# A change to a kernel

A Trainium2 kernel in Tile for eight cores. Each change is traced through the code before it is run; then its result is given, and at the end why.

## The inputs

From the reference program:

~~~python
kernel_name = 'mk_sandwich_d1_jaxref_r4_f5bb2b'
~~~

The reference program's inputs, by name, type and shape, before any split over the cores:

~~~text
L0_attn_x: bfloat16 [8, 512, 256]
L0_attn_Wqk_t: bfloat16 [256, 256]
L0_attn_Wv_t: bfloat16 [256, 256]
L0_attn_Wo_t: bfloat16 [256, 256]
L0_attn_tau_t: bfloat16 [16, 1, 1]
L0_attn_Wqk_c: bfloat16 [256, 256]
L0_attn_Wv_c: bfloat16 [256, 256]
L0_attn_Wo_c: bfloat16 [256, 256]
L0_attn_tau_c: bfloat16 [8, 1, 1]
L0_attn_ln1_w: bfloat16 [256]
L0_attn_ln1_b: bfloat16 [256]
L0_attn_ln2_w: bfloat16 [256]
L0_attn_ln2_b: bfloat16 [256]
L0_attn_gamma1: bfloat16 [256]
L0_attn_gamma2: bfloat16 [256]
L0_ffn_w_router: bfloat16 [256, 8]
L0_ffn_w1: bfloat16 [8, 256, 1024]
L0_ffn_b1: bfloat16 [8, 1024]
L0_ffn_w2: bfloat16 [8, 1024, 256]
L0_ffn_b2: bfloat16 [8, 256]
~~~

## The kernel

This version passes the check below. Parts that the changes do not touch are left out, as marked.

~~~python
import concourse.bass as bass
from concourse import mybir
from concourse.libnrt import TRN2_NUM_CORES_PER_NODE as NODE
from concourse.libnrt import PhysicalAddress, get_dma_mask_from_physical, logical_to_physical_core_id
BF = mybir.dt.bfloat16
F = mybir.dt.float32
U32 = mybir.dt.uint32
I16 = mybir.dt.int16
I32 = mybir.dt.int32
ET = mybir.EngineType
A = mybir.AluOpType
AF = mybir.ActivationFunctionType
X = mybir.AxisListType.X
EPS = 1e-5
NSB = 8
WHY = "counts of this core's 512 tokens, bounded by construction"
def phys(logical, node):
    return logical_to_physical_core_id(logical, node, trn_type="TRN2")
def mask(src, dst, node):
    return get_dma_mask_from_physical(phys(src, node), phys(dst, node))
def input_shard_spec():
    return {"L0_attn_x": (("core_a", "core_b", "hbm"), None, None)}
def kernel(tc, ins, outs):
    nc = tc.nc
    def behind(inst, prev):
        tc.add_manual_dep(inst.ins, prev.ins.name, mybir.DependencyInfo(mybir.DependencyClass.NoSync, mybir.DependencyReason.DATA))
    with tc.tile_pool(name="cp", bufs=1) as cp, tc.tile_pool(name="sp", bufs=2) as sp:
        ap_cm = tc.tile_pool(name="ap", bufs=2)
        wp = ap_cm.__enter__()
        pp_cm = tc.tile_pool(name="pp", bufs=1, space=bass.MemoryType.PSUM)
        pp = pp_cm.__enter__()
        n_ps = [0]
        def big(dt=F):
            n_ps[0] += 1
            return pp.tile([128, 1024 if dt == F else 2048], dt, name=f"big{n_ps[0]}", tag="big", bufs=2)
        def one(tag, dt=F):
            n_ps[0] += 1
            return pp.tile([128, 512 if dt == F else 1024], dt, name=f"{tag}{n_ps[0]}", tag=tag, bufs=3 if tag == "sb" else 1)
        def mt(tag, dt=F):
            n_ps[0] += 1
            return mp.tile([128, 512 if dt == F else 1024], dt, name=f"m{tag}{n_ps[0]}", tag=tag, bufs={"s": 3, "g": 1, "Y": 4}[tag])
        def sm(dt=F):
            return mt("s", dt)
        x = cp.tile([128, 4, 256], BF, name="x")
        xv = ins["L0_attn_x"][0].rearrange("(p t) d -> p t d", t=4)
        nc.sync.dma_start(out=x[:, 0:2, :], in_=xv[:, 0:2, :])
        nc.scalar.dma_start(out=x[:, 2:4, :], in_=xv[:, 2:4, :])
        rows1 = cp.tile([4, 128], BF, name="rows1")
        rows = cp.tile([84, 128], BF, name="rows")
        tau_b = cp.tile([128, 16], BF, name="tau_b")
        def loadw(name, dst):
            nc.sync.dma_start(out=dst, in_=ins[name].rearrange("(k p) e -> p k e", p=128))
        def loadrow(dst, name):
            nc.sync.dma_start(out=dst, in_=ins[name].rearrange("(k p) -> k p", p=128))
        wt = wp.tile([128, 2, 512], BF, name="wt", bufs=1)
        nc.sync.dma_start(out=tau_b[:], in_=ins["L0_attn_tau_t"].rearrange("h a b -> (a b h)").partition_broadcast(128))
        loadw("L0_attn_Wqk_t", wt[:, :, 0:256])
        loadrow(rows1[0:2, :], "L0_attn_ln1_w")
        loadrow(rows1[2:4, :], "L0_attn_ln1_b")
        loadw("L0_attn_Wv_t", wt[:, :, 256:512])
        wr = cp.tile([128, 2, 8], BF, name="wr")
        loadw("L0_ffn_w_router", wr[:])
        gam = wp.tile([128, 2, 256], BF, name="gam", bufs=1)
        nc.sync.dma_start(out=gam[:, 0, :], in_=ins["L0_attn_gamma1"][:].partition_broadcast(128))
        wo_t = wp.tile([128, 2, 264], BF, name="wo_t", bufs=1)
        loadw("L0_attn_Wo_t", wo_t[:, :, 0:256])
        nc.sync.dma_start(out=gam[:, 1, :], in_=ins["L0_attn_gamma2"][:].partition_broadcast(128))
        wo_c = wp.tile([128, 2, 264], BF, name="wo_c", bufs=1)
        loadw("L0_attn_Wo_c", wo_c[:, :, 0:256])
        tauc_b = cp.tile([128, 8], BF, name="tauc_b")
        nc.sync.dma_start(out=tauc_b[:], in_=ins["L0_attn_tau_c"].rearrange("h a b -> (a b h)").partition_broadcast(128))
# ... lines 72 to 75 left out
        wqk_c = wp.tile([128, 2, 256], BF, name="wqk_c", bufs=1)
        loadw("L0_attn_Wqk_c", wqk_c[:])
        wv_c = wp.tile([128, 2, 256], BF, name="wv_c", bufs=1)
        loadw("L0_attn_Wv_c", wv_c[:])
        w1 = cp.tile([128, 8, 2, 1024], BF, name="w1")
        w2 = cp.tile([128, 8, 8, 256], BF, name="w2")
# ... lines 82 to 84 left out
        ident = cp.tile([128, 128], BF, name="ident")
        epst = cp.tile([128, 1], F, name="epst")
        eps2 = cp.tile([128, 1], F, name="eps2")
        wrm = wp.tile([128, 512], BF, name="wrm", bufs=1)
        qA = wp.tile([128, 4, 16, 32], BF, name="qA", bufs=1)
        qB = wp.tile([128, 4, 16, 32], BF, name="qB", bufs=1)
        V = wp.tile([128, 4, 16, 17], BF, name="V", bufs=1)
        onesF = wp.tile([128, 128], F, name="onesF", bufs=1)
        cmask = wp.tile([128, 128], F, name="cmask", bufs=1)
        iota8 = cp.tile([128, 4, 8], F, name="iota8")
        utri = cp.tile([128, 128], BF, name="utri")
        onesB = cp.tile([128, 128], BF, name="onesB")
        iota1 = cp.tile([128, 512], I16, name="iota1")
        every = cp.tile([128, 8, 4, 256], BF, name="every")
        xg = cp.tile([128, 2, 2, 1024], BF, name="xg")
        yeb = [cp.tile([128, 2, 1024], BF, name=f"ye{i}") for i in range(2)]
        mv0 = cp.tile([128, 4, 2], F, name="mv0")
        r0 = cp.tile([128, 4, 1], F, name="r0")
        r1 = cp.tile([128, 4, 1], F, name="r1")
        nm1 = cp.tile([128, 4, 1], F, name="nm1")
        st16 = cp.tile([128, 16], F, name="st16")
        vec1 = cp.tile([128, 4], F, name="vec1")
        vec = cp.tile([128, 84], F, name="vec")
        xh = wp.tile([128, 4, 256], BF, name="xh", bufs=1)
        xT = wp.tile([128, 2, 512], BF, name="xT", bufs=1)
        lnT = wp.tile([128, 2, 512], BF, name="lnT", bufs=1)
        sq_ = wp.tile([128, 4, 16, 16], F, name="sq_", bufs=1)
        q2 = cp.tile([128, 4, 16], F, name="q2")
        rem = cp.tile([128, 4, 16], F, name="rem")
        aT, bT = {}, {}
        bm = [wp.tile([128, 4, 512], BF, name=f"bm{i}", bufs=1) for i in range(2)]
        Xc = cp.tile([128, 4, 8], F, name="Xc")
        XR = cp.tile([128, 4, 8], F, name="XR")
        csb = cp.tile([128, 8], F, name="csb")
        tauc = cp.tile([128, 2], F, name="tauc")
        att = wp.tile([128, 4, 256], BF, name="att", bufs=1)
        wT = wp.tile([128, 2, 2, 256], BF, name="wT", bufs=1)
        wrc = wp.tile([128, 2, 8], BF, name="wrc", bufs=1)
        nm0 = cp.tile([128, 4, 1], F, name="nm0")
        attT = wp.tile([128, 2, 512], BF, name="attT", bufs=1)
        Y = []
        def Yv(t, n=256):
            return Y[t][:, 0:n]
        def tsl(t):
            return slice(t * 128, t * 128 + 128)
        with tc.manual_schedule(engines={ET.PE, ET.DVE, ET.Activation, ET.Pool}):
            nc.scalar.preload_act_table_set("natural_log_exp_and_others")
            nc.vector.memset(wrm[:], 0.0)
            nc.gpsimd.memset(ident[:], 1.0)
            nc.gpsimd.affine_select(out=ident[:], in_=ident[:], compare_op=A.is_equal, fill=0.0, base=0,
                                    pattern=[[-1, 128]], channel_multiplier=1)
            nc.gpsimd.memset(epst[:], EPS)
            nc.gpsimd.memset(eps2[:], EPS * EPS)
            nc.vector.memset(qA[:, :, :, 16:32], 0.0)
            nc.vector.memset(qA[:, :, :, 19:22], -0.5)
            nc.vector.memset(V[:, :, :, 16:17], 1.0)
            nc.gpsimd.memset(qB[:, :, :, 16:32], 0.0)
            nc.gpsimd.memset(qB[:, :, :, 16:19], -0.5)
            xv_ = big(BF)
            xps, vps = xv_[:, 0:1024], xv_[:, 1024:2048]
            scr = big()
            def warm0(n, cols=512):
                for _ in range(n):
                    nc.tensor.matmul(scr[:, 0:cols], lhsT=wrm[:, 0:128], rhs=wrm[:, 0:cols], start=True, stop=True)
            def xTt(t):
                for k in range(2):
                    nc.tensor.transpose(xps[:, k * 512 + t * 128 : k * 512 + t * 128 + 128], x[:, t, k * 128 : k * 128 + 128], ident[:])
            warm0(5)
            sts = [sp.tile([128, 6], F, name="st", tag="st", bufs=4) for _ in range(4)]
            for t in range(5):
# ... lines 155 to 158 left out
                if t == 2:
                    nc.vector.tensor_scalar(out=st16[:], in0=tau_b[:], scalar1=-0.25, scalar2=1e-30, op0=A.mult, op1=A.max)
                if t == 3:
                    nc.vector.scalar_tensor_tensor(out=st16[:], in0=tau_b[:], scalar=0.25, in1=st16[:], op0=A.mult, op1=A.max)
            nc.scalar.activation(st16[:], st16[:], AF.Ln)
            nc.scalar.activation(st16[:], st16[:], AF.Exp, scale=0.5)
# ... lines 165 to 169 left out
            nc.scalar.activation(r1[:], r1[:], AF.Exp, scale=-0.5)
            nc.vector.scalar_tensor_tensor(out=nm1[:], in0=mv0[:, :, 0:1], scalar=-1.0, in1=r1[:], op0=A.mult, op1=A.mult)
            nc.tensor.transpose(vps[:, 0:4], rows1[:], ident[0:4, 0:4])
            warm0(2)
            for k in range(2):
                wv_ = wt[:, k, 0:256].rearrange("p (h d) -> p h d", d=16)
                nc.gpsimd.tensor_tensor(out=wv_, in0=wv_, in1=st16[:].unsqueeze(2).to_broadcast([128, 16, 16]), op=A.mult)
            for i, w in enumerate((wo_t, wo_c)):
                for k in range(2):
                    nc.gpsimd.tensor_tensor(out=w[:, k, 0:256], in0=w[:, k, 0:256], in1=gam[:, i, :], op=A.mult)
            for t in (0, 2, 3):
                nc.vector.tensor_scalar(out=xh[:, t, :], in0=x[:, t, :], scalar1=r1[:, t, :], scalar2=nm1[:, t, :],
                                        op0=A.mult, op1=A.add)
            nc.scalar.activation(xh[:, 1, :], x[:, 1, :], AF.Identity, scale=r1[:, 1, :], bias=nm1[:, 1, :])
            nc.vector.tensor_copy(out=vec1[:], in_=vps[:, 0:4])
            lq = [one("sb", BF), one("sb", BF), one("sb", BF), one("sa", BF)]
            lps = [[lq[0][:, 0:256], lq[1][:, 0:256]], [lq[2][:, 0:256], lq[3][:, 0:256]]]
            for h in range(2):
# ... lines 188 to 192 left out
                nc.vector.tensor_scalar(out=lnT[:, 0, hs], in0=lps[h][0], scalar1=vec1[:, 0:1], scalar2=vec1[:, 2:3],
                                        op0=A.mult, op1=A.add)
                nc.scalar.activation(lnT[:, 1, hs], lps[h][1], AF.Identity, scale=vec1[:, 1:2], bias=vec1[:, 3:4])
                warm0(1)
            for k in range(2):
                nc.scalar.copy(out=xT[:, k, :], in_=xps[:, k * 512 : k * 512 + 512])
            def proj(ps, w, n):
                for t in range(4):
                    for k in range(2):
                        nc.tensor.matmul(ps[:, t * n : t * n + n], lhsT=lnT[:, k, t * 128 : t * 128 + 128], rhs=w[:, k, :],
                                         start=k == 0, stop=k == 1)
            pjt = {}
            def pq(g):
                return pjt[g].rearrange("p (t h d) -> p t h d", t=4, d=16)
            def projq(g):
                proj(pjt[g], wt[:, :, 64 * g : 64 * g + 64], 64)
            def hsl(g):
                return slice(4 * g, 4 * g + 4)
            def qsum(g):
                nc.vector.reduce_sum(out=q2[:, :, hsl(g)], in_=sq_[:, :, hsl(g), :], axis=X)
            def qsplit(g, n=1):
                hs = slice(4 * g, 4 * g + 4 * n)
                def col(q, i):
                    return q[:, :, hs, i : i + 1].rearrange("p t h o -> p t (h o)")
                nc.vector.tensor_copy(out=col(qA, 16), in_=q2[:, :, hs])
                nc.vector.tensor_copy(out=col(qB, 19), in_=q2[:, :, hs])
                nc.vector.tensor_tensor(out=rem[:, :, hs], in0=q2[:, :, hs], in1=col(qA, 16), op=A.subtract)
                nc.vector.tensor_tensor(out=col(qA, 17), in0=q2[:, :, hs], in1=col(qA, 16), op=A.subtract)
                nc.vector.tensor_tensor(out=col(qB, 20), in0=q2[:, :, hs], in1=col(qA, 16), op=A.subtract)
                nc.vector.tensor_tensor(out=col(qA, 18), in0=rem[:, :, hs], in1=col(qA, 17), op=A.subtract)
                nc.vector.tensor_tensor(out=col(qB, 21), in0=rem[:, :, hs], in1=col(qA, 17), op=A.subtract)
            def abT(g, act):
                ps = [one("sb", BF), one("sb", BF)]
                for j, src in enumerate((qA, qB)):
                    for t in range(4):
                        nc.tensor.transpose(ps[j][:, t * 128 : t * 128 + 128],
                                            src[:, t, 4 * g : 4 * g + 4, :].rearrange("p h d -> p (h d)"), ident[:])
                aT[g] = wp.tile([128, 512], BF, name="aT", tag="aT")
                bT[g] = wp.tile([128, 512], BF, name="bT", tag="bT")
                nc.vector.tensor_copy(out=aT[g][:], in_=ps[0][:, 0:512])
                if act:
                    nc.scalar.copy(out=bT[g][:, 256:512], in_=ps[1][:, 256:512])
                    nc.vector.tensor_copy(out=bT[g][:, 0:256], in_=ps[1][:, 0:256])
                else:
                    nc.vector.tensor_copy(out=bT[g][:], in_=ps[1][:, 0:512])
                    for hh in range(4):
                        eng = nc.vector if g == 1 and hh < 2 else nc.gpsimd
                        eng.tensor_copy(out=bm[g % 2][32 * hh : 32 * hh + 32, hh, :], in_=bT[g][32 * hh : 32 * hh + 32, :])
            for g in range(2):
                pjt[g] = one("sb")[:, 0:256]
                projq(g)
            nc.scalar.copy(out=qA[:, :, hsl(0), 0:16], in_=pq(0))
            nc.scalar.activation(sq_[:, :, hsl(0), :], qA[:, :, hsl(0), 0:16], AF.Square)
            nc.vector.tensor_copy(out=qB[:, :, hsl(0), 0:16], in_=pq(0))
            pj = one("sa")
            for g in (2, 3):
                pjt[g] = pj[:, 256 * (g - 2) : 256 * (g - 2) + 256]
                projq(g)
            vp = big()
            proj(vp, wt[:, :, 256:512], 256)
            wps_ = one("sb", BF)
            for i, w in enumerate((wo_t, wo_c)):
                for k in range(2):
# ... lines 256 to 259 left out
            qsplit(0)
            wTf = wT[:].rearrange("p i j d -> p (i j d)")
            nc.vector.tensor_copy(out=qA[:, :, hsl(1), 0:16], in_=pq(1))
            for t in range(4):
                nc.scalar.copy(out=V[:, t, :, 0:16], in_=vp[:, t * 256 : t * 256 + 256].rearrange("p (h d) -> p h d", d=16))
            nc.scalar.activation(r0[:], mv0[:, :, 1:2], AF.Ln, bias=epst[:])
            nc.scalar.activation(r0[:], r0[:], AF.Exp, scale=-0.5)
            abT(0, True)
            nc.gpsimd.memset(onesB[:], 1.0)
            def sqp(g):
                nc.gpsimd.tensor_tensor(out=sq_[:, :, hsl(g), :], in0=qA[:, :, hsl(g), 0:16], in1=qA[:, :, hsl(g), 0:16], op=A.mult)
            sqp(1)
            nc.gpsimd.memset(bm[1][:], 0.0)
            NU = 24
            PS, E = {}, {}
            def S(u):
                pr_, n = divmod(u, 3)
                g = pr_ // 2
                w = 512 if g == 0 or n else 256
                PS[u] = ps = big() if w == 512 else one("sb")
                if 2 <= u < 6:
                    nc.tensor.matmul(ps[:, 0:512], lhsT=ident[:], rhs=wrm[:], start=True, stop=True)
                for i in range(2):
                    hh = 2 * (pr_ % 2) + i
                    p = slice(32 * hh, 32 * hh + 32)
                    for jb, o, c0 in (((2, 0, 256),), ((0, 0, 0),), ((3, 384, 384), (1, 0, 128)))[n]:
                        if g == 0:
                            a_, b_ = aT[0][p, tsl(jb)], bT[0][p, c0:512]
                        else:
                            a_, b_ = aT[g][:, tsl(jb)], bm[g % 2][:, hh, c0:512]
                        nc.tensor.matmul(ps[:, w * i + o : w * i + o + 512 - c0], lhsT=a_, rhs=b_, start=True, stop=True)
            def ex(u):
                w = 512 if u % 3 else 256
                ps = PS[u][:].rearrange("p (i n) -> p i n", i=2)
                E[u] = wp.tile([128, 2, w], BF, name="E", tag=f"E{w}", bufs=6 if u % 3 else 3)
                nc.scalar.activation(E[u][:], ps[:, :, 0:w], AF.Exp, scale=2.0)
            def up(pr_, i, jb, ib):
                n, o = ((1, 128 * ib), (2, 128 * ib - 128), (0, 128 * ib - 256), (2, 384))[jb]
                return E[3 * pr_ + n][:, i, o : o + 128]
            lowb = {}
            def T(u):
                pr_, n = divmod(u, 3)
                blocks = [(i, a, b) for i in range(2) for a, b in (((2, 3),), ((0, 1), (0, 2), (0, 3)), ((1, 2), (1, 3)))[n]]
                ps = one("sb", BF) if u < NU - 1 else sm(BF)
                w = len(blocks) * 128
                Lt = wp.tile([128, w], BF, name="Lt", tag=f"L{w}", bufs=3)
                for q, (i, a, b) in enumerate(blocks):
                    nc.tensor.transpose(ps[:, q * 128 : q * 128 + 128], up(pr_, i, a, b), ident[:])
                    lowb[pr_, i, b, a] = Lt[:, q * 128 : q * 128 + 128]
                nc.vector.tensor_copy(out=Lt[:], in_=ps[:, 0:w])
            avt = {}
            def AV(pr_, half):
                g, hp = divmod(pr_, 2)
                if pr_ == 7 and half == 0:
                    avt[g] = sm()
                elif hp == 0 and half == 0:
                    avt[g] = one("sa")
                avv = avt[g][:, 0:272].rearrange("p (t h d) -> p t h d", t=4, h=4)
                for ib in ((0, 2), (3, 1))[half]:
                    for i in range(2):
                        for jb in range(4):
                            e = up(pr_, i, jb, ib) if jb <= ib else lowb[pr_, i, jb, ib]
                            nc.tensor.matmul(avv[:, ib, 2 * hp + i, :], lhsT=e, rhs=V[:, jb, 2 * pr_ + i, :],
                                             start=jb == 0, stop=jb == 3)
                if half == 0:
                    return
                av = avv[:, :, 2 * hp : 2 * hp + 2, :]
                rc = wp.tile([128, 4, 2, 1], F, name="rc", tag="rc")
                nc.vector.reciprocal(out=rc[:], in_=av[:, :, :, 16:17])
                c0 = g * 64 + hp * 32
                nc.vector.tensor_tensor(out=att[:, :, c0 : c0 + 32].rearrange("p t (h d) -> p t h d", h=2),
                                        in0=av[:, :, :, 0:16], in1=rc[:].to_broadcast([128, 4, 2, 16]), op=A.mult)
            def attT_(k):
                ps = sm(BF) if k else one("sb", BF)
                for t in range(4):
                    nc.tensor.transpose(ps[:, tsl(t)], att[:, t, k * 128 : k * 128 + 128], ident[:])
                nc.vector.tensor_copy(out=attT[:, k, :], in_=ps[:, 0:512])
            def yinit(t):
                Y.append(mt("Y"))
                nc.scalar.activation(Yv(t), x[:, t, :], AF.Identity, scale=r0[:, t, :], bias=nm0[:, t, :])
            def yacc(k, last=False):
                for t in range(4):
                    nc.tensor.matmul(Yv(t, 264), lhsT=attT[:, k, tsl(t)], rhs=wo_t[:, k, :], start=False, stop=last, skip_group_check=True)
            def chain(g):
                nc.vector.tensor_copy(out=qB[:, :, hsl(g), 0:16], in_=qA[:, :, hsl(g), 0:16])
                qsum(g)
                qsplit(g)
            def qnat(g):
                nc.vector.tensor_copy(out=qA[:, :, hsl(g), 0:16], in_=pq(g))
                sqp(g)
                nc.gpsimd.tensor_copy(out=qB[:, :, hsl(g), 0:16], in_=qA[:, :, hsl(g), 0:16])
            def router():
                ps = one("sb")
                for t in range(4):
                    for k in range(2):
                        nc.tensor.matmul(ps[:, t * 8 : t * 8 + 8], lhsT=xT[:, k, t * 128 : t * 128 + 128], rhs=wr[:, k, :],
                                         start=k == 0, stop=k == 1)
                for k in range(2):
                    nc.tensor.matmul(ps[:, 32:40], lhsT=onesB[:], rhs=wr[:, k, :], start=k == 0, stop=k == 1)
                nc.vector.tensor_copy(out=Xc[:].rearrange("p t e -> p (t e)"), in_=ps[:, 0:32])
                nc.vector.tensor_copy(out=csb[:], in_=ps[:, 32:40])
                nc.gpsimd.tensor_tensor(out=nm0[:], in0=mv0[:, :, 0:1], in1=r0[:], op=A.mult)
                nc.gpsimd.tensor_scalar(out=nm0[:], in0=nm0[:], scalar1=-1.0, scalar2=None, op0=A.mult)
                for j in range(2):
                    nc.vector.scalar_tensor_tensor(out=wrc[:, j, :], in0=csb[:], scalar=-1.0 / 256, in1=wr[:, j, :], op0=A.mult, op1=A.add)
                for t in range(4):
                    nc.gpsimd.tensor_scalar(out=XR[:, t, :], in0=csb[:], scalar1=mv0[:, t, 0:1], scalar2=None, op0=A.mult)
                nc.gpsimd.tensor_tensor(out=Xc[:], in0=Xc[:], in1=XR[:], op=A.subtract)
                nc.gpsimd.tensor_tensor(out=XR[:], in0=Xc[:], in1=r0[:].to_broadcast([128, 4, 8]), op=A.mult)
            def wext():
                ps = one("sb")
                for i in range(2):
                    for k in range(2):
                        for j in range(2):
                            o = i * 16 + k * 8
                            nc.tensor.matmul(ps[:, o : o + 8], lhsT=wT[:, i, j, k * 128 : k * 128 + 128], rhs=wrc[:, j, :],
                                             start=j == 0, stop=j == 1)
                for i, w in enumerate((wo_t, wo_c)):
                    nc.vector.tensor_copy(out=w[:, :, 256:264], in_=ps[:, i * 16 : i * 16 + 16].rearrange("p (k e) -> p k e", e=8))
            def consts1():
                for hh in range(4):
                    nc.vector.tensor_scalar(out=tauc[32 * hh : 32 * hh + 32, :], in0=tauc_b[32 * hh : 32 * hh + 32, hh:8:4],
                                            scalar1=2.0 * 512.0 ** -0.5, scalar2=None, op0=A.mult)
                nc.gpsimd.memset(onesF[:], 1.0)
                nc.gpsimd.memset(cmask[:], -1e30)
                for hh in range(4):
                    nc.gpsimd.memset(cmask[32 * hh : 32 * hh + 32, 32 * hh : 32 * hh + 32], 0.0)
                for e in range(8):
                    nc.gpsimd.memset(iota8[:, :, e : e + 1], float(e))
                nc.gpsimd.memset(utri[:], 1.0)
                nc.gpsimd.affine_select(out=utri[:], in_=utri[:], compare_op=A.is_gt, fill=0.0, base=0,
                                        pattern=[[1, 128]], channel_multiplier=-1)
                nc.gpsimd.iota(iota1[:], pattern=[[1, 512]], base=0, channel_multiplier=0)
                for i in range(2):
                    nc.gpsimd.memset(yeb[i][:], 0.0)
                nc.gpsimd.memset(xg[:, :, :, 512:1024], 0.0)
            def vecs():
                ps = one("sb", BF)
                nc.tensor.transpose(ps[:, 0:84], rows[:], ident[0:84, 0:84])
                nc.vector.tensor_copy(out=vec[:], in_=ps[:, 0:84])
            side = {
                0: [router, lambda: qnat(2)],
                1: [lambda: abT(1, False)],
                2: [lambda: qnat(3)],
                3: [lambda: qsum(2)],
                4: [lambda: qsum(3)],
                5: [lambda: qsplit(2, 2), lambda: nc.gpsimd.memset(bm[0][:], 0.0)],
                6: [lambda: abT(2, False)],
                9: [wext],
                11: [lambda: abT(3, False), consts1],
                15: [vecs],
                17: [lambda: attT_(0)],
            }
            S(0)
            S(1)
            ex(0)
            nc.vector.tensor_copy(out=wTf, in_=wps_[:])
            chain(1)
            avq = []
            for u in range(NU):
                if u + 1 < NU:
                    ex(u + 1)
                for v in ([u + 2] if u + 2 < 6 else []) + ([u + 3] if 6 <= u + 3 < NU else []):
                    S(v)
                if u == NU - 1:
                    pp_cm.__exit__(None, None, None)
                    mp_cm = tc.tile_pool(name="mp", bufs=1, space=bass.MemoryType.PSUM, reuse_waits="tile")
                    mp = mp_cm.__enter__()
                    for t in range(4):
                        yinit(t)
                    Y_ = mt("g")
                T(u)
                if avq:
                    AV(*avq.pop(0))
                if u % 3 == 2:
                    avq += [(u // 3, 0), (u // 3, 1)]
                for f in side.get(u, ()):
                    f()
            for t in range(4):
                nc.vector.memset(Y[t][:, 256:264], 0.0)
            AV(*avq.pop(0))
            AV(*avq.pop(0))
            yacc(0)
            gbw = sm()
            def warm(n, cols=512):
                for _ in range(n):
                    nc.tensor.matmul(gbw[:, 0:cols], lhsT=ident[:], rhs=wt[:, 0, 0:cols], start=True, stop=True, skip_group_check=True)
            warm(2)
            attT_(1)
            warm(2)
        def lntiles(name):
            return (cp.tile([128, 4, 2], F, name="mv" + name), cp.tile([128, 4, 1], F, name="r" + name),
                    cp.tile([128, 4, 1], F, name="nm" + name))
        def bn(src, mv, t):
            st = sp.tile([128, 6], F, name="st", tag="st", bufs=4)
            nc.vector.bn_stats(out=st[:], in_=src)
            nc.vector.bn_aggr(out=mv[:, t, :], in_=st[:])
        def rs(h, r, var, scale=1.0):
            hs = slice(2 * h, 2 * h + 2)
            nc.scalar.activation(r[:, hs, :], var[:, hs, :], AF.Ln, bias=epst[:], scale=scale)
            nc.scalar.activation(r[:, hs, :], r[:, hs, :], AF.Exp, scale=-0.5)
        def neg(h, nmr, mean, r):
            hs = slice(2 * h, 2 * h + 2)
            nc.vector.scalar_tensor_tensor(out=nmr[:, hs, :], in0=mean[:, hs, :], scalar=-1.0, in1=r[:, hs, :], op0=A.mult, op1=A.mult)
        lcT = wp.tile([128, 2, 512], BF, name="lcT", bufs=1)
        qc = wp.tile([128, 4, 256], BF, name="qc", bufs=1)
        GI = wp.tile([128, 2, 128], F, name="GI", bufs=1)
        vT = wp.tile([128, 2, 512], BF, name="vT", bufs=1)
        L = wp.tile([128, 2, 128], F, name="L", bufs=1)
        nmx = cp.tile([128, 2], F, name="nmx")
        Pc = wp.tile([128, 2, 128], BF, name="Pc", bufs=1)
        den = cp.tile([128, 2], F, name="den")
        PW = wp.tile([128, 2, 264], BF, name="PW", bufs=1)
# ... lines 473 to 475 left out
        lgs = wp.tile([128, 4, 8], F, name="lgs", bufs=1)
        mc = wp.tile([128, 4, 8], F, name="mc", bufs=1)
        mx = cp.tile([128, 4, 8], F, name="mx")
        mi = cp.tile([128, 4, 8], U32, name="mi")
        x1 = cp.tile([128, 4, 256], F, name="x1")
        zh = cp.tile([128, 4, 256], BF, name="zh")
        ss = cp.tile([128, 4, 2, 2, 8], BF, name="ss")
        sf = cp.tile([128, 4, 2, 8], F, name="sf")
        mif = cp.tile([128, 4, 2], F, name="mif")
        nmc = cp.tile([128, 4, 1], F, name="nmc")
        v4 = cp.tile([128, 4, 1], F, name="v4")
        pr = cp.tile([128, 4, 8], F, name="pr")
        ps_ = cp.tile([128, 4, 1], F, name="ps_")
        gw = cp.tile([128, 4, 2], F, name="gw")
        cnti = cp.tile([1, 32], I32, name="cnti")
        cntf = cp.tile([1, 32], F, name="cntf")
        gg = cp.tile([128, 4, 2], F, name="gg")
        sq = ss[:].rearrange("p t a j e -> p t a (j e)")
        def regs(lo, engines, mn, mx_):
            return nc.values_load_multi_w_load_instructions(cnti[0:1, lo : lo + 8], engines=engines, min_val=mn, max_val=mx_,
                                                            skip_runtime_bounds_check_because=WHY)[1]
        shp = {}
        def shapes(key, eng, et):
            vals = regs(8, [et], 1, 512)
            shp[key] = [eng.shape_register(e) for e in range(8)]
            for e0 in range(0, 8, 4):
                eng.move_shape(shp[key][e0 : e0 + 4], [[(1, vals[e])] for e in range(e0, e0 + 4)])
        ALL = {ET.PE, ET.DVE, ET.Activation}
        with tc.manual_schedule(engines=ALL):
            yacc(1, True)
            warm(5)
            def stats(mv):
                sts = [sp.tile([128, 6], F, name="st", tag="st", bufs=4) for _ in range(4)]
                for t, ag in ((0, ()), (1, (0, 1)), (2, ()), (3, ())):
                    nc.vector.bn_stats(out=sts[t][:], in_=Yv(t))
                    for a in ag:
                        nc.vector.bn_aggr(out=mv[:, a, :], in_=sts[a][:])
                return lambda: [nc.vector.bn_aggr(out=mv[:, a, :], in_=sts[a][:]) for a in (2, 3)]
            aggr23 = stats(mv2)
            rs(0, r2, mv2[:, :, 1:2])
            neg(0, nm2, mv2[:, :, 0:1], r2)
            aggr23()
            tpp = [sm(BF), sm(BF)]
            def norm2(t):
                if t % 2 == 0:
                    nc.vector.tensor_scalar(out=xh[:, t, :], in0=Yv(t), scalar1=mv2[:, t, 0:1], scalar2=r2[:, t, :],
                                            op0=A.subtract, op1=A.mult)
                else:
                    nc.scalar.activation(xh[:, t, :], Yv(t), AF.Identity, scale=r2[:, t, :], bias=nm2[:, t, :])
                for k in range(2):
                    nc.tensor.transpose(tpp[k][:, tsl(t)], xh[:, t, k * 128 : k * 128 + 128], ident[:])
            def evac2(h):
                nc.vector.tensor_scalar(out=lcT[:, 0, h * 256 : h * 256 + 256], in0=tpp[0][:, h * 256 : h * 256 + 256], scalar1=vec[:, 64:65],
                                        scalar2=vec[:, 66:67], op0=A.mult, op1=A.add)
                nc.scalar.activation(lcT[:, 1, h * 256 : h * 256 + 256], tpp[1][:, h * 256 : h * 256 + 256], AF.Identity, scale=vec[:, 65:66],
                                     bias=vec[:, 67:68])
            def qk2(h):
                qps = sm()
                for i in range(2):
                    for k in range(2):
                        nc.tensor.matmul(qps[:, i * 256 : i * 256 + 256], lhsT=lcT[:, k, tsl(2 * h + i)], rhs=wqk_c[:, k, :],
                                         start=k == 0, stop=k == 1)
                (nc.scalar.copy if h else nc.vector.tensor_copy)(out=qc[:, 2 * h : 2 * h + 2, :].rearrange("p t d -> p (t d)"), in_=qps[:])
            norm2(0)
            norm2(1)
            warm(1)
            rs(1, r2, mv2[:, :, 1:2])
            neg(1, nm2, mv2[:, :, 0:1], r2)
            evac2(0)
            norm2(2)
            norm2(3)
            warm(1)
            evac2(1)
            qk2(0)
            qk2(1)
            gps = Y_[:, 0:256]
            for t in range(4):
                for m in range(2):
                    nc.tensor.matmul(gps[:, tsl(m)], lhsT=qc[:, t, tsl(m)], rhs=qc[:, t, tsl(m)], start=t == 0 and m == 0, stop=t == 3,
                                     skip_group_check=True)
            nc.vector.scalar_tensor_tensor(out=GI[:], in0=gps.rearrange("p (m c) -> p m c", m=2), scalar=-0.5,
                                           in1=ident[:].unsqueeze(1).to_broadcast([128, 2, 128]), op0=A.mult, op1=A.mult)
            vps = [sm(), sm()]
            for m in range(2):
                for k in range(2):
                    nc.tensor.matmul(vps[m][:], lhsT=wv_c[:, k, tsl(m)], rhs=lcT[:, k, :], start=k == 0, stop=k == 1)
                if m == 0:
                    nc.scalar.copy(out=vT[:, m, :], in_=vps[m][:])
                    nc.tensor.matmul(gps, lhsT=onesF[:], rhs=GI[:].rearrange("p m c -> p (m c)"), start=False, stop=True,
                                     skip_group_check=True)
            warm(6)
            for m in range(2):
                nc.vector.scalar_tensor_tensor(out=L[:, m, :], in0=gps[:, tsl(m)], scalar=tauc[:, m : m + 1], in1=cmask[:],
                                               op0=A.mult, op1=A.add)
            for m in range(2):
                nc.vector.tensor_reduce(out=nmx[:, m : m + 1], in_=L[:, m, :], axis=X, op=A.max, negate=True)
                nc.scalar.activation(Pc[:, m, :], L[:, m, :], AF.Exp, bias=nmx[:, m : m + 1], accum_out=den[:, m : m + 1])
            nc.scalar.copy(out=vT[:, 1, :], in_=vps[1][:])
            for m in range(2):
                nc.vector.reciprocal(out=den[:, m : m + 1], in_=den[:, m : m + 1])
                nc.vector.tensor_scalar(out=Pc[:, m, :], in0=Pc[:, m, :], scalar1=den[:, m : m + 1], scalar2=None, op0=A.mult)
                ps = sm()
                nc.tensor.matmul(ps[:, 0:264], lhsT=Pc[:, m, :], rhs=wo_c[:, m, :], start=True, stop=True)
                if m == 0:
                    nc.scalar.copy(out=PW[:, m, :], in_=ps[:, 0:264])
                else:
                    nc.vector.tensor_copy(out=PW[:, m, :], in_=ps[:, 0:264])
            warm(1)
            for m in range(2):
                for t in range(4):
                    nc.tensor.matmul(Yv(t, 264), lhsT=vT[:, m, tsl(t)], rhs=PW[:, m, :], start=False, stop=m == 1, skip_group_check=True)
            warm(13)
            sqd = wp.tile([128, 256], F, name="sqd", bufs=1)
            def x1u(t):
                nc.vector.scalar_tensor_tensor(out=x1[:, t, :], in0=Yv(t), scalar=r3[:, t, :], in1=x[:, t, :], op0=A.mult, op1=A.add)
            def sq4(t):
                nc.scalar.activation(sqd[:], x1[:, t, :], AF.Square, bias=nmc[:, t, :], accum_out=v4[:, t, :])
            def zh_(t):
                nc.scalar.activation(zh[:, t, :], x1[:, t, :], AF.Identity, scale=r4[:, t, :], bias=nm4[:, t, :])
            yr = sq_[:].rearrange("p t h d -> p t (h d)")
            def x1v(t):
                nc.scalar.activation(yr[:, t, :], Yv(t), AF.Identity, scale=r3[:, t, :])
                nc.gpsimd.tensor_tensor(out=x1[:, t, :], in0=yr[:, t, :], in1=x[:, t, :], op=A.add)
            def lg(t):
                nc.vector.scalar_tensor_tensor(out=lgs[:, t, :], in0=mc[:, t, :], scalar=r3[:, t, :], in1=Xc[:, t, :], op0=A.mult, op1=A.add)
            aggr23 = stats(mv3)
            for t in range(4):
                nc.vector.tensor_tensor(out=mc[:, t, :], in0=Y[t][:, 256:264], in1=XR[:, t, :], op=A.add)
            rs(0, r3, mv3[:, :, 1:2])
            aggr23()
# ... lines 606 to 631 left out
            nc.scalar.activation(r4[:], r4[:], AF.Exp, scale=-0.5)
            pos = sm()
            pv = pos[:, 0:64].rearrange("p (t a) -> p t a", t=4)
            nc.tensor.matmul(pv, lhsT=utri[:], rhs=sq[:, :, 0, :], start=True, stop=False, skip_group_check=True)
            for i in range(1, 4):
                nc.tensor.matmul(pv[:, i:4, :], lhsT=onesB[:], rhs=sq[:, 0 : 4 - i, 0, :], start=False, stop=False, skip_group_check=True)
            for i in range(4):
                nc.tensor.matmul(pv, lhsT=onesB[:], rhs=sq[:, i, 1, :].unsqueeze(1).to_broadcast([128, 4, 16]), start=False, stop=i == 3,
                                 skip_group_check=True)
            pos2 = sm()
# ... lines 642 to 646 left out
            P = cp.tile([128, 2, 4, 512], BF, name="P", bufs=1)
            def P_(j, t):
                nc.vector.tensor_scalar(out=P[:, j, t, :], in0=iota1[:], scalar1=gg[:, t, j : j + 1], scalar2=None, op0=A.is_equal)
# ... lines 650 to 675 left out
            gh = cp.tile([128, 4, 2, 2], BF, name="gh")
# ... lines 677 to 679 left out
        ap_cm = tc.tile_pool(name="fw", bufs=2, reuse_waits="tile")
        wp = ap_cm.__enter__()
        pp_cm = tc.tile_pool(name="fp", bufs=1, space=bass.MemoryType.PSUM, reuse_waits="tile")
        fp = pp_cm.__enter__()
        def ft(tag, bufs, dt=F):
            n_ps[0] += 1
            return fp.tile([128, 512 if dt == F else 1024], dt, name=f"f{n_ps[0]}", tag=tag, bufs=bufs)
        with tc.manual_schedule(engines=ALL):
            xes = {}
            def takeA(e):
                xes[e] = wp.tile([128, 2, 1024], BF, name="xe", tag="xe", bufs=3)
                nc.vector.tensor_copy(out=xes[e][:, :, 0:512], in_=xg[:, :, 0, bass.ds(sA[e], 512)])
            def takeB(e):
                nc.vector.tensor_copy(out=xes[e][:, :, bass.ds(cA[e], 512)], in_=xg[:, :, 1, bass.ds(sB[e], 512)])
            def take(e):
                takeA(e)
                takeB(e)
# ... lines 697 to 709 left out
            def ptt(q, b):
                for i in range(4):
                    sb = 2 * q + b
                    nc.tensor.transpose(ptp[q][:, b * 512 + i * 128 : b * 512 + i * 128 + 128],
                                        P[:, sb // 4, i, sb % 4 * 128 : sb % 4 * 128 + 128], ident[:])
# ... lines 715 to 719 left out
        PT = wp.tile([128, NSB, 512], BF, name="PTs", bufs=1)
        yS = wp.tile([128, 2, 2, 1024], BF, name="yS", bufs=1)
        hTs, ypss = {}, {}
        def ffn1(e, m):
            if m == 0:
                hTs[e] = wp.tile([128, 8, 512], BF, name="hT", tag="hT", bufs=2)
            pe, ac = shp["pe"][e], shp["act"][e]
            ps = ft("h", 4)
            for k in range(2):
                nc.tensor.matmul(ps[:].shape_from_register(pe), lhsT=w1[:, e, k, m * 128 : m * 128 + 128],
                                 rhs=xes[e][:, k, 0:512].shape_from_register(pe), start=k == 0, stop=k == 1)
            return nc.scalar.activation(hTs[e][:, m, :].shape_from_register(ac), ps[:].shape_from_register(ac), AF.Gelu_apprx_tanh,
                                        bias=vec[:, e * 8 + m : e * 8 + m + 1])
        def ffn2(e, k, ms):
            if 0 in ms:
                ypss[e, k] = ft("y", 2)
            yps, pe, dv = ypss[e, k], shp["pe"][e], shp["dve"][e]
            for m in ms:
                nc.tensor.matmul(yps[:].shape_from_register(pe), lhsT=w2[:, e, m, k * 128 : k * 128 + 128],
                                 rhs=hTs[e][:, m, :].shape_from_register(pe), start=m == 0, stop=m == 7)
            if 7 in ms:
                nc.vector.tensor_scalar(out=yeb[e % 2][:, k, 0:512].shape_from_register(dv), in0=yps[:].shape_from_register(dv),
                                        scalar1=vec[:, 68 + e * 2 + k : 69 + e * 2 + k], scalar2=None, op0=A.add)
        def give(e, k0, k1):
            nc.vector.tensor_copy(out=yS[:, k0:k1, 0, bass.ds(sA[e], 512)], in_=yeb[e % 2][:, k0:k1, 0:512])
            nc.vector.tensor_copy(out=yS[:, k0:k1, 1, bass.ds(sB[e], 512)], in_=yeb[e % 2][:, k0:k1, bass.ds(cA[e], 512)])
        def pt(q):
            nc.vector.tensor_copy(out=PT[:, 2 * q : 2 * q + 2, :].rearrange("p s n -> p (s n)"), in_=ptp[q][:])
        wsl = wp.tile([128, NSB], F, name="wsl", bufs=1)
        ysb = wp.tile([128, NSB, 256], BF, name="ysb", bufs=1)
        mv5, r5, nm5 = lntiles("5")
        mine = wp.tile([128, 4, 256], BF, name="mine", bufs=1)
        f5 = wp.tile([128, 4, 256], F, name="f5", bufs=1)
        with tc.manual_schedule(engines=ALL):
# ... lines 754 to 807 left out
            def bn5(t):
                sts[t] = sp.tile([128, 6], F, name="st", tag="st", bufs=4)
                nc.vector.bn_stats(out=sts[t][:], in_=opss[t][:, 0:256])
            def ag5(t):
                nc.vector.bn_aggr(out=mv5[:, t, :], in_=sts[t][:])
                behind(nc.scalar.activation(r5[:, t, :], mv5[:, t, 1:2], AF.Ln, bias=epst[:]), lnexp)
                nc.scalar.activation(r5[:, t, :], r5[:, t, :], AF.Exp, scale=-0.5)
            def st5(t):
                bn5(t)
                ag5(t)
            def sub5(t):
                nc.vector.tensor_scalar(out=f5[:, t, :], in0=opss[t][:, 0:256], scalar1=mv5[:, t, 0:1], scalar2=None, op0=A.subtract)
            def out5(t):
                nc.vector.scalar_tensor_tensor(out=mine[:, t, :], in0=f5[:, t, :], scalar=r5[:, t, :], in1=x1[:, t, :], op0=A.mult, op1=A.add)
# ... lines 822 to 851 left out
~~~

## The check

Each version is built for the chip and then run in the instruction-level simulator with its race detector on. The run must end, and the outputs must be finite and agree with the reference within bounds. A version can fail by a data race, a semaphore race, a deadlock, NaN or inf, wrong values, a read of memory that it has not written, or a refusal by the build. The simulator fills memory that was never written with NaN and refuses most reads of bytes that still belong to an earlier tile. Tile gives a tile its slot at its first write; tiles of one tag take their slots in the order in which the code first writes them, while other ready work may be reordered; a deadlock over slots is found when the kernel is built.

## Change 1, to the kernel above

~~~diff
--- before.py
+++ after.py
@@ -38,7 +38,7 @@
             return pp.tile([128, 512 if dt == F else 1024], dt, name=f"{tag}{n_ps[0]}", tag=tag, bufs=3 if tag == "sb" else 1)
         def mt(tag, dt=F):
             n_ps[0] += 1
-            return mp.tile([128, 512 if dt == F else 1024], dt, name=f"m{tag}{n_ps[0]}", tag=tag, bufs={"s": 3, "g": 1, "Y": 4}[tag])
+            return mp.tile([128, 512 if dt == F else 1024], dt, name=f"m{tag}{n_ps[0]}", tag=tag, bufs=4)
         def sm(dt=F):
             return mt("s", dt)
         x = cp.tile([128, 4, 256], BF, name="x")
@@ -58,8 +58,8 @@
         loadrow(rows1[0:2, :], "L0_attn_ln1_w")
         loadrow(rows1[2:4, :], "L0_attn_ln1_b")
         loadw("L0_attn_Wv_t", wt[:, :, 256:512])
-        wr = cp.tile([128, 2, 8], BF, name="wr")
-        loadw("L0_ffn_w_router", wr[:])
+        wr = cp.tile([128, 2, 9], BF, name="wr")
+        loadw("L0_ffn_w_router", wr[:, :, 0:8])
         gam = wp.tile([128, 2, 256], BF, name="gam", bufs=1)
         nc.sync.dma_start(out=gam[:, 0, :], in_=ins["L0_attn_gamma1"][:].partition_broadcast(128))
         wo_t = wp.tile([128, 2, 264], BF, name="wo_t", bufs=1)
@@ -119,7 +119,6 @@
         tauc = cp.tile([128, 2], F, name="tauc")
         att = wp.tile([128, 4, 256], BF, name="att", bufs=1)
         wT = wp.tile([128, 2, 2, 256], BF, name="wT", bufs=1)
-        wrc = wp.tile([128, 2, 8], BF, name="wrc", bufs=1)
         nm0 = cp.tile([128, 4, 1], F, name="nm0")
         attT = wp.tile([128, 2, 512], BF, name="attT", bufs=1)
         Y = []
@@ -133,6 +132,7 @@
             nc.gpsimd.memset(ident[:], 1.0)
             nc.gpsimd.affine_select(out=ident[:], in_=ident[:], compare_op=A.is_equal, fill=0.0, base=0,
                                     pattern=[[-1, 128]], channel_multiplier=1)
+            nc.gpsimd.memset(wr[:, :, 8:9], -1.0 / 256)
             nc.gpsimd.memset(epst[:], EPS)
             nc.gpsimd.memset(eps2[:], EPS * EPS)
             nc.vector.memset(qA[:, :, :, 16:32], 0.0)
@@ -277,7 +277,7 @@
                 g = pr_ // 2
                 w = 512 if g == 0 or n else 256
                 PS[u] = ps = big() if w == 512 else one("sb")
-                if 2 <= u < 6:
+                if u in (2, 3, 5):
                     nc.tensor.matmul(ps[:, 0:512], lhsT=ident[:], rhs=wrm[:], start=True, stop=True)
                 for i in range(2):
                     hh = 2 * (pr_ % 2) + i
@@ -311,10 +311,10 @@
             def AV(pr_, half):
                 g, hp = divmod(pr_, 2)
                 if pr_ == 7 and half == 0:
-                    avt[g] = sm()
+                    avt[g, 1] = sm()
                 elif hp == 0 and half == 0:
-                    avt[g] = one("sa")
-                avv = avt[g][:, 0:272].rearrange("p (t h d) -> p t h d", t=4, h=4)
+                    avt[g, 0] = avt[g, 1] = one("sa")
+                avv = avt[g, hp][:, 0:272].rearrange("p (t h d) -> p t h d", t=4, h=4)
                 for ib in ((0, 2), (3, 1))[half]:
                     for i in range(2):
                         for jb in range(4):
@@ -323,6 +323,11 @@
                                              start=jb == 0, stop=jb == 3)
                 if half == 0:
                     return
+                if pr_ != 6:
+                    norm_av(pr_)
+            def norm_av(pr_):
+                g, hp = divmod(pr_, 2)
+                avv = avt[g, hp][:, 0:272].rearrange("p (t h d) -> p t h d", t=4, h=4)
                 av = avv[:, :, 2 * hp : 2 * hp + 2, :]
                 rc = wp.tile([128, 4, 2, 1], F, name="rc", tag="rc")
                 nc.vector.reciprocal(out=rc[:], in_=av[:, :, :, 16:17])
@@ -352,16 +357,14 @@
                 ps = one("sb")
                 for t in range(4):
                     for k in range(2):
-                        nc.tensor.matmul(ps[:, t * 8 : t * 8 + 8], lhsT=xT[:, k, t * 128 : t * 128 + 128], rhs=wr[:, k, :],
+                        nc.tensor.matmul(ps[:, t * 8 : t * 8 + 8], lhsT=xT[:, k, t * 128 : t * 128 + 128], rhs=wr[:, k, 0:8],
                                          start=k == 0, stop=k == 1)
                 for k in range(2):
-                    nc.tensor.matmul(ps[:, 32:40], lhsT=onesB[:], rhs=wr[:, k, :], start=k == 0, stop=k == 1)
+                    nc.tensor.matmul(ps[:, 32:40], lhsT=onesB[:], rhs=wr[:, k, 0:8], start=k == 0, stop=k == 1)
                 nc.vector.tensor_copy(out=Xc[:].rearrange("p t e -> p (t e)"), in_=ps[:, 0:32])
                 nc.vector.tensor_copy(out=csb[:], in_=ps[:, 32:40])
                 nc.gpsimd.tensor_tensor(out=nm0[:], in0=mv0[:, :, 0:1], in1=r0[:], op=A.mult)
                 nc.gpsimd.tensor_scalar(out=nm0[:], in0=nm0[:], scalar1=-1.0, scalar2=None, op0=A.mult)
-                for j in range(2):
-                    nc.vector.scalar_tensor_tensor(out=wrc[:, j, :], in0=csb[:], scalar=-1.0 / 256, in1=wr[:, j, :], op0=A.mult, op1=A.add)
                 for t in range(4):
                     nc.gpsimd.tensor_scalar(out=XR[:, t, :], in0=csb[:], scalar1=mv0[:, t, 0:1], scalar2=None, op0=A.mult)
                 nc.gpsimd.tensor_tensor(out=Xc[:], in0=Xc[:], in1=XR[:], op=A.subtract)
@@ -371,11 +374,14 @@
                 for i in range(2):
                     for k in range(2):
                         for j in range(2):
-                            o = i * 16 + k * 8
-                            nc.tensor.matmul(ps[:, o : o + 8], lhsT=wT[:, i, j, k * 128 : k * 128 + 128], rhs=wrc[:, j, :],
+                            o = i * 18 + k * 9
+                            nc.tensor.matmul(ps[:, o : o + 9], lhsT=wT[:, i, j, k * 128 : k * 128 + 128], rhs=wr[:, j, :],
                                              start=j == 0, stop=j == 1)
                 for i, w in enumerate((wo_t, wo_c)):
-                    nc.vector.tensor_copy(out=w[:, :, 256:264], in_=ps[:, i * 16 : i * 16 + 16].rearrange("p (k e) -> p k e", e=8))
+                    for k in range(2):
+                        o = i * 18 + k * 9
+                        nc.vector.scalar_tensor_tensor(out=w[:, k, 256:264], in0=csb[:], scalar=ps[:, o + 8 : o + 9], in1=ps[:, o : o + 8],
+                                                       op0=A.mult, op1=A.add)
             def consts1():
                 for hh in range(4):
                     nc.vector.tensor_scalar(out=tauc[32 * hh : 32 * hh + 32, :], in0=tauc_b[32 * hh : 32 * hh + 32, hh:8:4],
@@ -399,12 +405,12 @@
                 nc.vector.tensor_copy(out=vec[:], in_=ps[:, 0:84])
             side = {
                 0: [router, lambda: qnat(2)],
-                1: [lambda: abT(1, False)],
-                2: [lambda: qnat(3)],
+                1: [lambda: qnat(3)],
+                2: [lambda: abT(1, False)],
                 3: [lambda: qsum(2)],
                 4: [lambda: qsum(3)],
                 5: [lambda: qsplit(2, 2), lambda: nc.gpsimd.memset(bm[0][:], 0.0)],
-                6: [lambda: abT(2, False)],
+                7: [lambda: abT(2, False)],
                 9: [wext],
                 11: [lambda: abT(3, False), consts1],
                 15: [vecs],
@@ -419,7 +425,7 @@
             for u in range(NU):
                 if u + 1 < NU:
                     ex(u + 1)
-                for v in ([u + 2] if u + 2 < 6 else []) + ([u + 3] if 6 <= u + 3 < NU else []):
+                for v in ([u + 2] if u + 2 < 7 else []) + ([u + 3] if 7 <= u + 3 < NU else []):
                     S(v)
                 if u == NU - 1:
                     pp_cm.__exit__(None, None, None)
@@ -427,7 +433,6 @@
                     mp = mp_cm.__enter__()
                     for t in range(4):
                         yinit(t)
-                    Y_ = mt("g")
                 T(u)
                 if avq:
                     AV(*avq.pop(0))
@@ -435,6 +440,7 @@
                     avq += [(u // 3, 0), (u // 3, 1)]
                 for f in side.get(u, ()):
                     f()
+            norm_av(6)
             for t in range(4):
                 nc.vector.memset(Y[t][:, 256:264], 0.0)
             AV(*avq.pop(0))
@@ -444,7 +450,7 @@
             def warm(n, cols=512):
                 for _ in range(n):
                     nc.tensor.matmul(gbw[:, 0:cols], lhsT=ident[:], rhs=wt[:, 0, 0:cols], start=True, stop=True, skip_group_check=True)
-            warm(2)
+            warm(1)
             attT_(1)
             warm(2)
         def lntiles(name):
@@ -544,11 +550,11 @@
             evac2(0)
             norm2(2)
             norm2(3)
-            warm(1)
             evac2(1)
             qk2(0)
+            warm(1)
             qk2(1)
-            gps = Y_[:, 0:256]
+            gps = sm()[:, 0:256]
             for t in range(4):
                 for m in range(2):
                     nc.tensor.matmul(gps[:, tsl(m)], lhsT=qc[:, t, tsl(m)], rhs=qc[:, t, tsl(m)], start=t == 0 and m == 0, stop=t == 3,
~~~

### Trace

1. Hunks in order.
 - `mt`: every tag gets `bufs=4`.
 - `wr` grows to `[128, 2, 9]` with a DMA into columns 0:8; `wrc` goes; a Pool memset puts -1/256 into column 8.
 - `S`: dummy matmul for u in (2, 3, 5) only.
 - `AV`: `avt` keyed by (g, hp); `norm_av` split out, skipped for pr_ 6.
 - `router`: reads `wr[:, k, 0:8]`, no `wrc`.
 - `wext`: groups of 9 columns, with `scalar_tensor_tensor` forming the columns.
 - `side`: qnat(3) at 1, abT(1) at 2, abT(2) at 7. S lookahead threshold 6 becomes 7.
 - `Y_` goes; `norm_av(6)` runs after the loop; one warm(2) becomes warm(1); a warm moves; `gps = sm()[:, 0:256]`.

2. PSUM space. Each `mt` tile is 2 KiB, one bank. Tag "g" is no longer requested in printed code, so "Y" 4 + "s" 4 = 8 banks, exactly the memory. Before it was 4 + 1 + 3 = 8. It fits. Whether the omitted lines name `Y_` is not visible.

3. Column 8 of `wr`. Row (p, k) has 9 bf16 elements. The DMA writes 0:8, the memset writes 8:9, and the bytes are disjoint. -1/256 is a power of two, exact in bf16. Both are written before `wext` at u=9; the router reads 0:8 only. Every read byte has a writer.

4. `wext` layout. o = i*18 + k*9 gives 0, 9, 18, 27; the last column is 35. Could one group's `start` damage another? The Trainium skill's PSUM page says a first matmul clears the bits of the bank, not the data. Each j pair completes before the next group, so finished columns keep their values.

5. `wext` operands and arithmetic. `in0=csb[:]` is SBUF, `in1=ps[:, o : o + 8]` is PSUM, and the scalar `ps[:, o + 8 : o + 9]` is a PSUM pointer. The same PSUM page allows VectorE one tensor input from PSUM and does not count pointer scalars. Legal; all start at partition 0. Value: sum_d W[d]·wr[d,e] + csb[e]·sum_d W[d]·(-1/256) equals W·(wr - csb/256), the old result with one rounding fewer. `csb` holds the same column sum on every partition because `lhsT=onesB`, is written at u=0 and is not rewritten in printed code. Correct.

6. Do the Y banks still carry set written-bits for `yacc` with `start=False`? Y is seeded by ScalarE in `yinit`, so the bits must come from earlier matmuls. If Y, the first tag, falls on the banks of "big" as its creation order suggests, the last users are S(22) and S(23). S(22), n=1, writes all 512 columns in each of two banks. S(23), n=2, writes 384:512, then a second `start` clears and sets 0:384. Columns 0:264 are set in all four. Dropping the dummy at u=4 touches only `ps[:, 0:512]` of a tile that S(4), n=1, fully overwrites with `start=True`. No reader depended on it.

7. New S order. u=0: S(2); u=1: S(3); u=2: S(4); u=3: S(5); u=4: S(6), S(7); u=5: S(8); u=20: S(23). Each number occurs once. S(6) needs `aT[1]` and `bm[1]`: abT(1) is traced at u=2, before u=4. ex(6) is at u=5, after S(6). Big slots: S(7) at u=4 needs S(4)'s, freed by ex(4) at u=3; S(8) needs S(5)'s, freed by ex(5) at u=4.

8. "sb", three slots. At u=7: S(9), written at u=6, lives to ex(9) at u=8; T(7) is evacuated by its DVE copy; abT(2) needs two. 1 + 2 = 3, and T(7)'s copy precedes abT's copies on DVE. No cycle. S(12), at u=9, finds `aT[2]` from u=7. `bm[0]` is cleared at u=5, before abT(2). qnat(3) at u=1 reads `pj` before the next "sa" tile, AV(0,0) at u=3. That closes the side table.

9. "s", four slots. Order: T(23) #1, avt[3,1] #2, gbw #3, attT_(1) #4, tpp #5 #6, qk2 #7 #8, gps #9, vps #10 #11, ps #12 #13, pos #14, pos2 #15. gbw stays until the last warm(6), leaving three.
 - #5 and #6 take the slots of #1 and #2; #7 takes #4's.
 - #8 and #9 need tpp evacuated; `evac2(1)` stands before `qk2(0)`.
 - #10 and #11 need #7 and #8 evacuated, by the DVE and ScalarE copies before.
 - Fullest point: gbw, gps, vps[0], vps[1] = 4.
 - #12 takes vps[0], copied at m == 0; #13 takes gps, last read by the L instructions, or vps[1], already copied.
No waiting cycle.

10. gps in a shared bank. The first matmul (t=0, m=0) has `start`, clearing the bank's bits; m=1, t=0 finds clear bits and overwrites; the rest add. The later onesF matmul adds to set bits. Intervening vps and warm matmuls go to other live tiles, hence other banks. Same sums as before.

11. `avt` keys. For g=3, AV(6,0) binds both keys to an "sa" tile; AV(7,0) rebinds (3,1) to `sm()`. `norm_av(6)` reads (3,0), `norm_av(7)` reads (3,1). Columns come from the right tile. `attT_(1)` and its yacc follow both; `attT_(0)` uses heads 0 to 7 only.

12. `norm_av(6)` reads the "sa" tile after `pp_cm.__exit__`. Could a new mp tile overwrite that bank first? mp covers all eight banks, so one slot does overlap it. mp opens with `reuse_waits="tile"`, and a tile's release depends on all its accessors, so the overlapping tile's first write waits for this DVE read.

13. Can that wait close a cycle? If T(23) took the "sa" bank, T(23)'s evacuation precedes `norm_av(6)` on DVE and the wait would be circular. pp creates big, sb, sa in that order: banks 0-3, 4-6, 7. mp creates Y, then s: 0-3, 4-7. In that order T(23) gets bank 4, avt[3,1] 5, gbw 6, and attT_(1) bank 7. `attT_(1)` stands after `norm_av(6)` in the code. No cycle in this layout; the placement is inferred from creation order, and the Trainium skill does not say how it is chosen.

14. Weighing. The arithmetic, operands, tag counts and order all close. The riskiest access is the read of `avt[3, 0]` in `norm_av(6)` after its pool closes; `reuse_waits="tile"` with `attT_(1)` coming last closes it. If that failed, a slot deadlock or a stale read would come first. A pass is expected.

Verdict before the run: it passes the check (chance of passing: 66 in 100).

### Result

The version deadlocked.

~~~text
concourse.bass_interp.DeadlockException: Deadlock detected!
Core 0, ins I-1062, BassTilePoolBoundary (release boundary of pool pp) from kernel.py::431 deadlocked waiting for instruction I-1083, InstTensorTensor from kernel.py::335 to complete in instruction I-1062
Core 0, ins I-1062, BassTilePoolBoundary (release boundary of pool pp) from kernel.py::431 deadlocked waiting for instruction I-1082, InstReciprocal from kernel.py::333 to complete in instruction I-1062
Core 0, ins I-1062, BassTilePoolBoundary (release boundary of pool pp) from kernel.py::431 deadlocked waiting for instruction I-3683, BassTileRelease from test.py::544 to start in instruction I-1062
Core 0, ins I-1063, BassTilePoolBoundary (alloc boundary of pool mp) from kernel.py::433 deadlocked waiting for instruction I-1062, BassTilePoolBoundary (release boundary of pool pp) from kernel.py::431 to start in instruction I-1063
Core 0, ins I-1067, InstActivation from kernel.py::344 deadlocked waiting for instruction I-1063, BassTilePoolBoundary (alloc boundary of pool mp) from kernel.py::433 to complete in instruction I-1067
Core 0, ins I-1069, InstActivation from kernel.py::344 deadlocked waiting for instruction I-1063, BassTilePoolBoundary (alloc boundary of pool mp) from kernel.py::433 to complete in instruction I-1069
Core 0, ins I-1069, InstActivation from kernel.py::344 deadlocked waiting for instruction I-1067, InstActivation from kernel.py::344 to start in instruction I-1069
Core 0, ins I-1071, InstActivation from kernels/tile_own_2
~~~

## Trying a fix

Line 431 is `pp_cm.__exit__(None, None, None)`. Its release boundary I-1062 waits for I-1082 and I-1083, the reciprocal (line 333) and `tensor_tensor` (335) of `norm_av(6)`, which read a `pp` tile. The `mp` boundary I-1063 (433) waits for I-1062, and the `yinit` activations (344) wait for I-1063. The message is cut there. In the code, DVE must first do the copy of `T(23)`, whose `sm(BF)` tile is also in `mp`; only then comes `norm_av(6)`. That closes the cycle. The change's line `norm_av(6)` after the loop set it off. Every `pp` access must precede the exit in the code. Putting the call just before the exit supplies that, keeps the split `AV`, and leaves the pool sizes and the tile of `T(23)` alone.

~~~diff
--- before.py
+++ after.py
@@ -429,4 +429,5 @@
                     S(v)
                 if u == NU - 1:
+                    norm_av(6)
                     pp_cm.__exit__(None, None, None)
                     mp_cm = tc.tile_pool(name="mp", bufs=1, space=bass.MemoryType.PSUM, reuse_waits="tile")
@@ -441,5 +442,4 @@
                 for f in side.get(u, ()):
                     f()
-            norm_av(6)
             for t in range(4):
                 nc.vector.memset(Y[t][:, 256:264], 0.0)
~~~

`AV(6, 1)` is traced at u=22, so both halves are written before the moved read, and the DVE no longer needs an `mp` tile to finish with `pp`. After the loop only `mp` tiles are used. The patch adds no tile: "Y" and "s" still make eight banks, and the tag order of "s" is unchanged. What remains is a fault that the deadlock hid, in `wext`, the written-bits under Y, or left-out uses of "s". None shows in the printed lines. Chance of passing: 86 in 100.

The patched version passed the check.

The pass confirms that moving the read ahead of the exit ends the cycle; the patched version was not run on a chip. It cures the fault, but gives up the delay: DVE normalizes pair 6 before the copy of `T(23)`. In the printed code nothing is issued between `AV(6, 1)` and the moved call, so the exemption of pair 6 in `AV` now changes no order. "Every `pp` access must precede the exit" is wider than the runs show. "After the loop only `mp` tiles are used" holds for PSUM until `fp` opens. No printed place needs the same repair.

## Why change 1 failed

The rule comes from the message: the release boundary of a pool waits for accesses to the pool's tiles even when they are traced after it. Before the change, `AV(6, 1)` finished its reads at u=22, and no printed access to `pp` followed the exit.

The build stops while the instructions are being ordered, so no program exists and nothing reaches a chip.

The trace in hindsight. Step 12 reached the right line and closed it wrongly: "so the overlapping tile's first write waits for this DVE read". It took `reuse_waits="tile"` to reduce the hand-over to one bank, without evidence that it lifts the release boundary of the closed pool. The message shows boundaries for whole pools.

Step 13 then named the order that matters, "T(23)'s evacuation precedes `norm_av(6)` on DVE and the wait would be circular", but dismissed it by a guessed bank layout. The wait does not depend on which bank `T(23)` gets.

The printed order would have raised the doubt: `pp_cm.__exit__`, then `T(u)` on an `mp` tile, then `norm_av(6)` on a `pp` tile.

Step 14 ranked this access as the riskiest and still forecast a pass. Its claims that the order closes, and that `reuse_waits="tile"` with `attT_(1)` last closes the access, fail for the same reason.

To carry over. When a change moves a read past the exit of its tile's pool, check whether the read comes, by its engine's order or through what it depends on, behind an instruction that needs the pool opened in its place. `reuse_waits="tile"` on the new pool did not prevent that cycle here.
